# A change to a kernel

A Trainium2 kernel in raw Bass. Each change is traced through the code before it is run; then its result is given, and at the end why.

## The inputs

From the reference program:

~~~python
kernel_name = 'mk_cond_seq_d2_seqx_r2_47a4c6'
~~~

The reference program's inputs, by name, type and shape:

~~~text
x: float32 [8, 512, 512]
cond_2048: float32 [8, 1024]
mask_BxS_ik0: int32 [8, 512]
L0_cond_norm_scale: float32 [512]
L0_cond_norm_bias: float32 [512]
L0_cond_Wq: float32 [512, 512]
L0_cond_bq: float32 [512]
L0_cond_Wk: float32 [512, 512]
L0_cond_bk: float32 [512]
L0_cond_Wv: float32 [512, 512]
L0_cond_bv: float32 [512]
L0_cond_film_emb_W: float32 [1024, 1024]
L0_cond_film_emb_b: float32 [1024]
L0_cond_film_norm_scale: float32 [512]
L0_cond_film_norm_bias: float32 [512]
L0_cond_film_out_W: float32 [512, 512]
L0_cond_film_out_b: float32 [512]
L1_cond_ln1_g: float32 [512]
L1_cond_ln1_b: float32 [512]
L1_cond_Wqkv: float32 [512, 1536]
L1_cond_bqkv: float32 [1536]
L1_cond_Wproj: float32 [512, 512]
L1_cond_bproj: float32 [512]
L1_cond_W_ada: float32 [1024, 1536]
L1_cond_b_ada: float32 [1536]
L1_cond_W_in: float32 [512, 2048]
L1_cond_W_conv: float32 [1024, 1, 4]
L1_cond_b_conv: float32 [1024]
L1_cond_W_x: float32 [1024, 96]
L1_cond_W_dt: float32 [64, 1024]
L1_cond_b_dt: float32 [1024]
L1_cond_A_log: float32 [1024, 16]
L1_cond_D_param: float32 [1024]
L1_cond_W_out: float32 [1024, 512]
L1_cond_ln2_g: float32 [1024]
L1_cond_ln2_b: float32 [1024]
L1_cond_W_full: float32 [1024, 512]
L1_cond_b_full: float32 [512]
~~~

## The kernel

This version passes the check below. Parts that the changes do not touch are left out, as marked.

~~~python
from contextlib import ExitStack
import numpy as np
import concourse.bass as bass
from concourse import mybir
ALU = mybir.AluOpType
ACT = mybir.ActivationFunctionType
F32 = mybir.dt.float32
I32 = mybir.dt.int32
AX = mybir.AxisListType.X
P = 128
B, T, D, E = 8, 512, 512, 1024
TT, DC, EC = T // P, D // P, E // P
H0, DH0 = 16, 32
H1, DH1 = 8, 64
DI, N, RANK, TAPS = 1024, 16, 64, 4
IC = DI // P
XD = RANK + 2 * N
EPS = 1e-5
EXP_AND_LN = "natural_log_exp_and_others"
LN_NEAR_1 = "natural_log"
MASKED = -float(2 ** 100)
VECTORS = [
# ... lines 23 to 28 left out
COL, NCOL = {}, 0
# ... lines 30 to 33 left out
NCUR = VALID + TT
class Link:
    def __init__(self, eng, sem, per):
        self.eng, self.sem, self.per = eng, sem, per
    def begin(self, b, n=0):
        self.base, self.n = b * self.per, n
    def __call__(self, ins):
        ins.then_inc(self.sem, 1)
        self.n += 1
        self.eng.wait_ge(self.sem, self.base + self.n)
    def end(self):
        assert self.n == self.per, (self.n, self.per)
class Ring:
    def __init__(self, banks, full, emptied, uses):
        assert len(uses) % 2 == 0
        self.banks, self.full, self.emptied, self.uses = banks, full, emptied, uses
        self.names = [name for name, _ in uses]
    def bank(self, use):
        return self.banks[self.names.index(use) % 2]
    def at(self, b, use):
        return b * len(self.uses) + self.names.index(use) + 1
    def done(self, b, use):
        i = self.names.index(use)
        mine = [k for k, (_, e) in enumerate(self.uses) if e == self.uses[i][1]]
        return self.emptied[self.uses[i][1]], b * len(mine) + (mine.index(i) + 1)
    def wait_free(self, pe, b, use):
        i = self.names.index(use) - 2
        if i >= 0:
            pe.wait_ge(*self.done(b, self.names[i]))
        elif not (isinstance(b, int) and b == 0):
            mine = [k for k, (_, e) in enumerate(self.uses) if e == self.uses[i][1]]
            pe.wait_ge(self.emptied[self.uses[i][1]], b * len(mine) - (len(mine) - 1 - mine.index(len(self.uses) + i)))
def build(nc, a, out):
    ctx = ExitStack()
    with ctx:
        def sem(name, c=ctx):
            return c.enter_context(nc.semaphore(name))
        def sb(name, shape, dt=F32, c=ctx):
            return c.enter_context(nc.sbuf_tensor(name, shape, dt))
        x1_d = nc.dram_tensor("x1_d", (B, T, D), F32, kind="Internal").ap()
        xm_d = nc.dram_tensor("xm_d", (B, P, DC, T), F32, kind="Internal").ap()
        attn_d = nc.dram_tensor("attn_d", (B, T, D), F32, kind="Internal").ap()
        gate_d = nc.dram_tensor("gate_d", (B, D), F32, kind="Internal").ap()
        b_d = nc.dram_tensor("b_d", (B, N, T), F32, kind="Internal").ap()
        bank = [ctx.enter_context(nc.psum_tensor(f"bank{i}", [P, 512], F32)) for i in range(8)]
# ... lines 79 to 84 left out
        def col(name, c):
            return cols[:, COL[name] + c:COL[name] + c + 1]
        w_l0, w_l1 = sb("w_l0", [P, 4 * DC * D]), sb("w_l1", [P, 4 * DC * D])
        W, at = {}, 0
# ... lines 89 to 98 left out
        def load(eng, name):
            return eng.dma_start(W[name], a[name].rearrange("(c p) n -> p c n", p=P))
        with ExitStack() as early:
            X = sb("X", [P, TT, D], c=early)
# ... lines 103 to 105 left out
def setup(nc, a, bank, ident, cols, bq8, aneg, convw, per_batch, gate_d, X, load, arrived):
    ctx = ExitStack()
    with ctx:
        def sem(name):
            return ctx.enter_context(nc.semaphore(name))
        def sb(name, shape, dt=F32):
            return ctx.enter_context(nc.sbuf_tensor(name, shape, dt))
# ... lines 113 to 150 left out
            def _(pool):
                nc.gpsimd.memset(zeros[:], 0.0).then_inc(zeroed, 1)
                pool.wait_ge(zeroed, 1)
                nc.gpsimd.affine_select(out=ident[:], in_=zeros[:], compare_op=ALU.not_equal, fill=1.0, base=0,
                                        pattern=[[-1, P]], channel_multiplier=1).then_inc(ident_done, 1)
            @block.scalar
            def _(act):
                act.dma_start(aneg[:], a["L1_cond_A_log"].rearrange("(c p) n -> p c n", p=P)).then_inc(par_in, 16)
                act.dma_start(convw[:], a["L1_cond_W_conv"].rearrange("(c p) o k -> p c (o k)", p=P)).then_inc(par_in, 16)
                act.dma_start(wada[:], a["L1_cond_W_ada"].rearrange("(c p) n -> p c n", p=P)).then_inc(ada_in, 16)
                act.dma_start(ada_bias[:], a["L1_cond_b_ada"].rearrange("(o n) -> o n", o=1).to_broadcast([B, 3 * D])).then_inc(ada_in, 16)
                act.wait_ge(cond_in, 16)
                nc.scalar.activation(scond[:], cond[:], ACT.Silu).then_inc(silu_done, 1)
                act.wait_ge(par_in, 32)
                nc.scalar.activation(aneg[:], aneg[:], ACT.Exp).then_inc(a_exp, 1)
# ... lines 166 to 225 left out
def attend(nc, a, bank, ident, cols, col, bq8, per_batch, x1_d, xm_d, attn_d, X, W, load, arrived):
    ctx = ExitStack()
    with ctx:
        def sem(name):
            return ctx.enter_context(nc.semaphore(name))
        def sb(name, shape, dt=F32):
            return ctx.enter_context(nc.sbuf_tensor(name, shape, dt))
        wqkv, wproj = W["L1_cond_Wqkv"], W["L1_cond_Wproj"]
        bias = {k: sb(f"bias_{k}", [P, D]) for k in ("q", "v", "film", "v1", "proj")}
        H = sb("H", [P, TT, D])
        NT = sb("NT", [P, DC, T])
        KT = sb("KT", [P, DC, T])
        Q = sb("Q", [P, TT, D])
        QT = sb("QT", [P, DC, T])
        V = sb("V", [P, TT, D])
        ATT = sb("ATT", [P, DC, P])
# ... lines 242 to 248 left out
        XM = sb("XM", [P, DC, T])
        Q2, K2 = sb("Q2", [P, DC, T]), sb("K2", [P, DC, T])
        V2 = sb("V2", [P, TT, D])
        PR = sb("PR", [P, 2, TT, T])
        PT = sb("PT", [P, TT, T])
# ... lines 254 to 278 left out
        O_V, O_PV, O_P = 0, 4, 12
# ... lines 280 to 284 left out
        SLOTS = 1 + H1 * TT
        def l0_alone(l0, n):
            for g in range(SLOTS):
                l0(n, g)
# ... lines 289 to 291 left out
                def load_mask(n):
                    sp.wait_ge(mbias_done, n)
                    sp.dma_start(mask[:], a["mask_BxS_ik0"][bass.ds(n, 1), :].to_broadcast([P, T])).then_inc(mask_in, 16)
                def load_x(n):
                    stored, normed = sp.to_reg(n * 16), sp.to_reg(n * TT)
                    sp.wait_ge(x1_out, stored)
                    sp.wait_ge(x1hat, normed)
                    sp.dma_start(X[:], a["x"][n].rearrange("(t p) d -> p t d", p=P)).then_inc(x_in, 16)
                def store_l0(n):
                    sp.wait_ge(m1_done, n * M1 + M1)
                    sp.dma_start(x1_d[n].rearrange("(t p) d -> p t d", p=P), X[:]).then_inc(x1_out, 16)
                    sp.wait_ge(t1_done, n * T1 + T1)
                    sp.dma_start(xm_d[n], XM[:]).then_inc(xm_out, 16)
                def store_l1(b):
                    sp.wait_ge(o_done, b * O + O)
                    sp.dma_start(attn_d[b].rearrange("(t p) d -> p t d", p=P), H2[:]).then_inc(attn_out, 16)
# ... lines 308 to 343 left out
                def inv_std(n, i):
                    act.wait_ge(ln_var, n * 3 + i + 1)
                    nc.scalar.activation(rt[:], veps[:], ACT.Ln).then_inc(ln_ln, 1)
                    act.wait_ge(ln_ln, n * 3 + i + 1)
                    nc.scalar.activation(rs[:], rt[:], ACT.Exp, scale=-0.5).then_inc(ln_r0, 1)
# ... lines 349 to 399 left out
                    def probabilities(h, t):
                        act.wait_ge(smax, b * SC + h * TT + t + 1)
                        if h >= 2 and t == 0:
                            act.wait_ge(pt_full, b * PTN + (h - 1) * TT)
                        nc.scalar.activation(PR[:, h % 2, t, :], sc_bank[t % 2][:], ACT.Exp, bias=nsmax[:, h % 2, t:t + 1],
                                             accum_out=rsum[:, h, t:t + 1]).then_inc(pexp, 1)
# ... lines 406 to 427 left out
                def variance(src):
                    for t in range(TT):
                        last = nc.vector.bn_stats(stats[:, t, :], src[:, t, :])
                    link0(last)
                    nc.vector.memset(spare[:], 0.0)
                    for t in range(TT):
                        last = nc.vector.bn_aggr(mv[:, t, :], stats[:, t, :])
                    link0(last)
                    nc.vector.tensor_scalar(veps[:], mv[:, :, 1], EPS, None, ALU.add).then_inc(ln_var, 1)
                def norm(n, i, src, dst, ready):
                    dve.wait_ge(ln_r0, n * 3 + i + 1)
                    link0(nc.vector.tensor_tensor(rt[:], rs[:], rs[:], ALU.mult))
                    link0(nc.vector.scalar_tensor_tensor(out=rt[:], in0=rt[:], scalar=-0.5, in1=veps[:], op0=ALU.mult, op1=ALU.mult))
                    link0(nc.vector.scalar_tensor_tensor(out=rs[:], in0=rt[:], scalar=1.5, in1=rs[:], op0=ALU.add, op1=ALU.mult))
                    for t in range(TT):
                        nc.vector.tensor_scalar(dst[:, t, :], src[:, t, :], mv[:, t, 0:1], rs[:, t:t + 1],
                                                ALU.subtract, ALU.mult).then_inc(ready, 1)
                def l0_begin(n):
                    link0.begin(n)
                    dve.wait_ge(x_in, n * 16 + 16)
                    variance(X)
                    dve.wait_ge(t1_full, n * T1)
                    norm(n, 0, X, H, xhat)
# ... lines 451 to 521 left out
                    def score_max(h, t):
                        dve.wait_ge(sc_full, b * SC + h * TT + t + 1)
                        nc.vector.tensor_reduce(nsmax[:, h % 2, t:t + 1], sc_bank[t % 2][:], AX, ALU.max, negate=True).then_inc(smax, 1)
                    def head_out(h):
                        dve.wait_ge(pexp, b * SC + (h + 1) * TT)
                        link1(nc.vector.reciprocal(rrec[:, h, :], rsum[:, h, :]))
                        dve.wait_ge(o_full, b * O + O_PV + h + 1)
                        nc.vector.tensor_tensor(H2[:, :, h * DH1:(h + 1) * DH1],
                                                o_bank[:, 0:TT * DH1].rearrange("p (t d) -> p t d", d=DH1),
                                                rrec[:, h, :].unsqueeze(2).to_broadcast([P, TT, DH1]), ALU.mult).then_inc(o_done, 1)
# ... lines 532 to 563 left out
                def turn(dst, src, c):
                    for t in range(TT):
                        last = nc.tensor.transpose(dst[:, t * P:(t + 1) * P], src[:, t, c * P:(c + 1) * P], ident[:])
                    return last
                def product(dst, lhs, rhs):
                    for c in range(DC):
                        last = nc.tensor.matmul(dst[:], lhs(c), rhs(c), start=(c == 0), stop=(c == DC - 1))
                    return last
                def l0(n, g):
                    def m1_free(i):
                        pe.wait_ge(m1_done, n * M1 + max(i - 1, 0))
                    def turns(i):
                        pe.wait_ge(t1_done, n * T1 + i)
                    def t1_free(i):
                        pe.wait_ge(t1_done, n * T1 + max(i - 1, 0))
# ... lines 579 to 660 left out
                    def scores(h, t):
                        pe.wait_ge(pexp, b * SC + max(h * TT + t - 1, 0))
                        s = slice(h % 2 * DH1, h % 2 * DH1 + DH1)
                        nc.tensor.matmul(sc_bank[t % 2][:], Q2[s, h // 2, t * P:(t + 1) * P], K2[s, h // 2, :],
                                         start=True, stop=True).then_inc(sc_full, 1)
# ... lines 666 to 707 left out
def mix(nc, a, out, bank, ident, col, aneg, convw, x1_d, xm_d, attn_d, gate_d, b_d, W, load, arrived):
    ctx = ExitStack()
    with ctx:
        def sem(name):
            return ctx.enter_context(nc.semaphore(name))
        def sb(name, shape, dt=F32):
            return ctx.enter_context(nc.sbuf_tensor(name, shape, dt))
        HC, UC = IC // 2, IC // 4
        UNITS = 2 * N
        TURNED = (N + 1) * TT
        w_io, w_out, w_full = W["L1_cond_W_in"], W["L1_cond_W_out"], W["L1_cond_W_full"]
        w_x = sb("w_x", [P, IC, XD])
        w_dt = sb("w_dt", [RANK, DI])
        bias_full = sb("bias_full", [P, D])
        gate = sb("gate", [P, D])
        XM = sb("XM2", [P, DC, T])
        U = sb("U", [P, IC, T])
        G = sb("G", [P, IC, T])
        ZS = sb("ZS", [P, HC, T])
        delta = sb("delta", [P, IC, T])
        DU = sb("DU", [P, IC, T])
        brep = sb("brep", [P, 2, T])
        dA = sb("dA", [P, 2, UC, T])
        HS = sb("HS", [P, 2, HC, T])
        acc = sb("acc", [P, TT, HC * P])
        comb = sb("comb", [P, 2, 2 * D])
        e_abs, lnw = sb("e_abs", [P, T]), sb("lnw", [P, T])
        xdbl = sb("xdbl", [XD, T])
        C = sb("C", [P, TT, N])
# ... lines 737 to 740 left out
        attn_in, x1_in, out_done, brep_in = ([sem(f"{k}{i}") for i in range(2)] for k in ("attn_in", "x1_in", "out_done", "brep_in"))
        b_out = sem("b_out")
        conv0, conv_done, u_done = sem("conv0"), sem("conv_done"), sem("u_done")
        sp_abs, sp_exp, sp_w, sp_ln, du_done = sem("sp_abs"), sem("sp_exp"), sem("sp_w"), sem("sp_ln"), sem("du_done")
        zeroed, ud_done, g_done = sem("zeroed"), sem("ud_done"), sem("g_done")
        dA_done, scanned, dbu_done = sem("dA_done"), sem("scanned"), sem("dbu_done")
        yt_full, acc_done = sem("yt_full"), sem("acc_done")
        ln_var, ln_ln, ln_r0, chat = sem("ln2_var"), sem("ln2_ln"), sem("ln2_r0"), sem("chat")
        silu_done, out_ready = sem("silu2_done"), sem("out_ready")
        own_front, own_delta, own_tail = sem("front_dve"), sem("delta_dve"), sem("tail_dve")
        y_bank = bank[0:4]
        S_O, S_NORM, S_CT, S_F, S_OUT, EVERY = 2, 3, 4, 6, 7, 3
        S_DELTA1 = {1: 4, 4: 5, 7: 6, 10: 7}
        S_Z0, S_Z1 = {3: (0, 1), 13: (2, 3)}, {1: (4, 5), 2: (6, 7)}
        S_XR, S_XD = {4: (0, 1), 5: (2, 3), 6: (4, 5), 7: (6, 7)}, 9
        S_SILU_U = {7: (0, 1, 2, 3), 9: (4, 5, 6, 7)}
        S_DELTA0 = {10: 0, 11: 1, 12: 2, 13: 3}
        FRONT = range(min(S_XR), max(S_DELTA0) + 2)
        def s_out(t):
            return min(S_OUT + EVERY * t, N - 1)
        fv = Ring(bank[4:6], sem("fv_full"), {"act": sem("fv_act"), "dve": sem("fv_dve")},
                  [(f"xr{c}", "act") for c in range(IC)] + [("xd", "dve")] + [(f"dt{c}", "act") for c in range(4)] + [("C", "dve")]
                  + [(k, "act") for k in ("dt4", "z0", "z1", "dt5", "dt6", "dt7", "z2", "z3", "z4", "z5", "z6", "z7")])
        ta = Ring(bank[6:8], sem("ta_full"), {"act": sem("ta_act"), "dve": sem("ta_dve")},
                  [("o0", "dve"), ("c0a", "act"), ("c0b", "act"), ("o1", "dve"), ("f0", "dve"), ("c1a", "act"), ("c1b", "act"),
                   ("o2", "dve"), ("f1", "dve"), ("c2a", "act"), ("c2b", "act"), ("o3", "dve"), ("f2", "dve"), ("c3a", "act"),
                   ("c3b", "act"), ("f3", "dve")])
        def first(j):
            return isinstance(j, int) and j == 0
        with nc.Block() as block:
            @block.sync
            def _(sp):
                def load_xm(n):
                    sp.dma_start(XM[:], xm_d[n]).then_inc(xm_in, 16)
                def store_b(n):
                    sp.wait_ge(*fv.done(n, "xd"))
                    sp.dma_start(b_d[n], xdbl[RANK:RANK + N, :]).then_inc(b_out, 16)
                def load_row(j, b, n, new_batch):
                    used = None if first(j) and n < 2 else sp.to_reg(j * UNITS + 2 * n - 2)
                    if new_batch:
                        stored = sp.to_reg((b + 1) * 16)
                        sp.wait_ge(b_out, stored)
                    if used is not None:
                        sp.wait_ge(dbu_done, used)
                    sp.dma_start(brep[:, n % 2, :], b_d[b, n:n + 1, :].to_broadcast([P, T])).then_inc(brep_in[n % 2], 16)
                def load_attn(p, t):
                    sp.dma_start(comb[:, t % 2, D:2 * D], attn_d[p, t * P:(t + 1) * P, :]).then_inc(attn_in[t % 2], 16)
                def tail(p, g):
                    if g == 0:
                        sp.wait_ge(out_ready, p * TT)
                        sp.dma_start(gate[:], gate_d[bass.ds(p, 1), :].to_broadcast([P, D])).then_inc(gate_in, 16)
                        for t in range(2):
                            load_attn(p, t)
                    for t in range(TT):
                        if g == S_CT + EVERY * t:
                            sp.wait_ge(ta.full, ta.at(p, f"c{t}b"))
                            sp.dma_start(comb[:, t % 2, D:2 * D], x1_d[p, t * P:(t + 1) * P, :]).then_inc(x1_in[t % 2], 16)
                    for t in range(TT):
                        if g == s_out(t):
                            sp.wait_ge(out_ready, p * TT + t + 1)
                            sp.dma_start(out[p, t * P:(t + 1) * P, :], comb[:, t % 2, 0:D]).then_inc(out_done[t % 2], 16)
                            if t + 2 < TT:
                                load_attn(p, t + 2)
                def half0(b, p):
                    for g in range(N):
                        load_row(b * 2 + (g + 2) // N, b, (g + 2) % N, False)
                        if p is not None:
                            tail(p, g)
                def half1(b, n):
                    for g in range(N):
                        if g + 2 < N:
                            load_row(b * 2 + 1, b, g + 2, False)
                        elif n is not None:
                            load_row(n * 2, n, g + 2 - N, True)
                        if n is not None and g == max(S_Z1):
                            sp.wait_ge(fv.full, fv.at(b, "z7"))
                            load_xm(n)
                        if n is not None and g == S_XD:
                            store_b(n)
# ... lines 820 to 835 left out
            def _(pool):
                def half(j):
                    for n in range(N):
                        for s in range(2):
# ... lines 840 to 848 left out
                            nc.gpsimd.tensor_tensor(HS[:, n % 2, s * UC:(s + 1) * UC], DU[:, c:c + UC, :], brep[:, n % 2, :].unsqueeze(1).to_broadcast([P, UC, T]),
                                                    ALU.mult).then_inc(dbu_done, 1)
                def chunk(j, s):
                    return q * HC + s * UC
# ... lines 853 to 862 left out
            def _(act):
                def decay(j, q, n):
                    if n == 0:
                        act.wait_ge(du_done, j * HC + HC)
                    for s in range(2):
                        if not (first(j) and n == 0):
                            act.wait_ge(scanned, j * UNITS + 2 * n + s - 1)
                        for i in range(UC):
                            c = q * HC + s * UC + i
                            last = nc.scalar.activation(dA[:, s, i, 1:T], delta[:, c, 1:T], ACT.Exp, scale=aneg[:, c, n:n + 1])
                        last.then_inc(dA_done, 1)
                def softplus(n, c):
                    act.wait_ge(fv.full, fv.at(n, f"dt{c}"))
                    act.wait_ge(du_done, n * IC + c)
                    x, b_dt = fv.bank(f"dt{c}"), col("L1_cond_b_dt", c)
                    nc.scalar.activation(e_abs[:], x[:], ACT.Abs, bias=b_dt).then_inc(sp_abs, 1)
                    halves = 2 * n - 1 if c < HC else 2 * n
                    if not first(n):
                        act.wait_ge(dA_done, halves * UNITS)
                    nc.scalar.activation(delta[:, c, :], x[:], ACT.Relu, bias=b_dt).then_inc(fv.emptied["act"], 1)
                    act.wait_ge(sp_abs, n * IC + c + 1)
                    nc.scalar.activation(e_abs[:], e_abs[:], ACT.Exp, scale=-1.0).then_inc(sp_exp, 1)
                    act.wait_ge(sp_exp, n * IC + c + 1)
                    if not first(n):
                        act.wait_ge(dbu_done, halves * UNITS)
                    nc.scalar.activation(DU[:, c, :], e_abs[:], ACT.Identity, bias=1.0).then_inc(sp_w, 1)
                    act.preload_act_table_set(LN_NEAR_1)
                    nc.scalar.activation(lnw[:], e_abs[:], ACT.Ln, bias=1.0).then_inc(sp_ln, 1)
                    act.preload_act_table_set(EXP_AND_LN)
                def silu_z(b, c):
                    if c < HC:
                        act.wait_ge(g_done, b * IC)
                    else:
                        act.wait_ge(g_done, b * IC + (c - HC + 1))
                    act.wait_ge(fv.full, fv.at(b, f"z{c}"))
                    nc.scalar.activation(ZS[:, c % HC, :], fv.bank(f"z{c}")[:], ACT.Silu).then_inc(fv.emptied["act"], 1)
                def front(n, g):
                    if g in S_SILU_U:
                        for c in S_SILU_U[g]:
                            act.wait_ge(conv_done, n * IC + c + 1)
                            nc.scalar.activation(U[:, c, :], U[:, c, :], ACT.Silu).then_inc(u_done, 1)
                        act.preload_act_table_set(EXP_AND_LN)
                    if g - 1 in S_XR:
                        for c in S_XR[g - 1]:
                            if c == 0 and not first(n):
                                act.wait_ge(du_done, n * IC)
                                act.wait_ge(acc_done, (n * 2 - 1) * TURNED)
                            if c == HC and not first(n):
                                act.wait_ge(ud_done, n * HC)
                            act.wait_ge(fv.full, fv.at(n, f"xr{c}"))
                            if c < HC and not first(n):
                                act.wait_ge(dbu_done, (2 * n - 1) * UNITS)
                            if c >= HC:
                                act.wait_ge(conv_done, n * IC + c - HC + 1)
                            nc.scalar.activation(U[:, c, :], fv.bank(f"xr{c}")[:], ACT.Identity, scale=convw[:, c, TAPS - 1:TAPS],
                                                 bias=col("L1_cond_b_conv", c)).then_inc(conv0, 1)
                            nc.scalar.activation(DU[:, c % HC, :], fv.bank(f"xr{c}")[:], ACT.Identity).then_inc(fv.emptied["act"], 1)
                    if g - 1 in S_DELTA0:
                        softplus(n, S_DELTA0[g - 1])
                def tail(p, g):
                    for t in range(TT):
                        if g == S_NORM + EVERY * t:
                            act.wait_ge(ln_var, p * TT + t + 1)
                            nc.scalar.activation(rt[:, t:t + 1], veps[:, t:t + 1], ACT.Ln).then_inc(ln_ln, 1)
                            act.wait_ge(ln_ln, p * TT + t + 1)
                            nc.scalar.activation(rs[:, t:t + 1], rt[:, t:t + 1], ACT.Exp, scale=-0.5).then_inc(ln_r0, 1)
                        if g == S_CT + 1 + EVERY * t:
                            for k in range(2):
                                use = f"c{t}{'ab'[k]}"
                                act.wait_ge(ta.full, ta.at(p, use))
                                for i in range(DC):
                                    c = k * DC + i
                                    last = nc.scalar.activation(G[:, c, t * P:(t + 1) * P], ta.bank(use)[:, i * P:(i + 1) * P], ACT.Identity,
                                                                scale=col("L1_cond_ln2_g", c), bias=col("L1_cond_ln2_b", c))
                                last.then_inc(ta.emptied["act"], 1)
                    for t in range(TT):
                        if g == s_out(t):
                            act.wait_ge(*ta.done(p, f"f{t}"))
                            nc.scalar.activation(comb[:, t % 2, 0:D], comb[:, t % 2, 0:D], ACT.Silu).then_inc(silu_done, 1)
                            if g - 1 not in S_Z0:
                                act.preload_act_table_set(EXP_AND_LN)
                def half0(b, p):
                    for g in range(N):
                        if g + 1 < N:
                            decay(b * 2, 0, g + 1)
                        else:
                            decay(b * 2 + 1, 1, 0)
                        if p is not None:
                            tail(p, g)
                        if g - 1 in S_DELTA1:
                            softplus(b, S_DELTA1[g - 1])
                        for c in S_Z0.get(g - 1, ()):
                            silu_z(b, c)
                        if g - 1 in S_Z0:
                            act.preload_act_table_set(EXP_AND_LN)
                def half1(b, n):
                    act.preload_act_table_set(EXP_AND_LN)
                    for g in range(N):
                        if g + 1 < N:
                            decay(b * 2 + 1, 1, g + 1)
                        elif n is not None:
                            decay(n * 2, 0, 0)
                        if g == 0:
                            act.wait_ge(ta.full, b * len(ta.uses))
                            for c in range(HC, IC):
                                nc.scalar.activation(G[:, c, :], U[:, c, :], ACT.Identity, scale=col("L1_cond_D_param", c)).then_inc(ud_done, 1)
                        for c in S_Z1.get(g - 1, ()):
                            silu_z(b, c)
                        if g - 1 in S_Z1:
                            act.preload_act_table_set(EXP_AND_LN)
# ... lines 973 to 987 left out
            def _(dve):
# ... lines 989 to 991 left out
                def scan(j, n, s):
                    u = j * UNITS + 2 * n + s
                    dve.wait_ge(dA_done, u + 1)
                    dve.wait_ge(dbu_done, u + 1)
                    h = HS[:, n % 2, s * UC:(s + 1) * UC].rearrange("p i t -> p (i t)")
                    nc.vector.tensor_tensor_scan(h, dA[:, s].rearrange("p i t -> p (i t)"), h, 0.0, ALU.mult, ALU.add).then_inc(scanned, 1)
                def add(j, n):
                    for t in range(TT):
                        dve.wait_ge(yt_full, j * TURNED + n * TT + t + 1)
                        if n == 0:
                            nc.vector.tensor_scalar(acc[:, t, :], y_bank[t][:], C[:, t, n:n + 1], None, ALU.mult).then_inc(acc_done, 1)
                        else:
                            nc.vector.scalar_tensor_tensor(out=acc[:, t, :], in0=y_bank[t][:], scalar=C[:, t, n:n + 1], in1=acc[:, t, :],
                                                           op0=ALU.mult, op1=ALU.add).then_inc(acc_done, 1)
                def total(j, b, q):
                    for i in range(HC):
                        dve.wait_ge(yt_full, j * TURNED + N * TT + i + 1)
                        if q == 0:
                            nc.vector.scalar_tensor_tensor(out=G[:, i, :], in0=U[:, i, :], scalar=col("L1_cond_D_param", i),
                                                           in1=y_bank[i][:], op0=ALU.mult, op1=ALU.add).then_inc(acc_done, 1)
                        else:
                            dve.wait_ge(ud_done, b * HC + i + 1)
                            nc.vector.tensor_tensor(G[:, HC + i, :], y_bank[i][:], G[:, HC + i, :], ALU.add).then_inc(acc_done, 1)
                def gated(j, b, q):
                    for i in range(HC):
                        c = q * HC + i
                        dve.wait_ge(acc_done, j * TURNED + N * TT + i + 1)
                        dve.wait_ge(*fv.done(b, f"z{c}"))
                        nc.vector.tensor_tensor(G[:, c, :], G[:, c, :], ZS[:, i, :], ALU.mult).then_inc(g_done, 1)
                def finish_delta(n, c):
                    dve.wait_ge(sp_w, n * IC + c + 1)
                    link_delta(nc.vector.scalar_tensor_tensor(out=DU[:, c, :], in0=DU[:, c, :], scalar=1.0, in1=e_abs[:],
                                                              op0=ALU.subtract, op1=ALU.subtract))
                    dve.wait_ge(sp_ln, n * IC + c + 1)
                    link_delta(nc.vector.tensor_tensor(lnw[:], lnw[:], DU[:, c, :], ALU.subtract))
                    dve.wait_ge(*fv.done(n, f"dt{c}"))
                    link_delta(nc.vector.tensor_tensor(delta[:, c, :], lnw[:], delta[:, c, :], ALU.add))
                    nc.vector.tensor_tensor(DU[:, c, :], delta[:, c, :], U[:, c, :], ALU.mult).then_inc(du_done, 1)
                def front(n, g):
                    if g == min(S_XR):
                        link_front.begin(n)
                        link_delta.begin(n)
                    for c in S_XR.get(g - 1, ()):
                        dve.wait_ge(conv0, n * IC + c + 1)
                        dve.wait_ge(*fv.done(n, f"xr{c}"))
                        for k in range(TAPS - 1):
                            lag = TAPS - 1 - k
# ... lines 1039 to 1044 left out
                    if g == S_XD:
                        dve.wait_ge(fv.full, fv.at(n, "xd"))
                        dve.wait_ge(b_out, n * 16)
                        nc.vector.tensor_copy(xdbl[:], fv.bank("xd")[0:XD, :]).then_inc(fv.emptied["dve"], 1)
                    if g - 1 in S_DELTA0:
                        finish_delta(n, S_DELTA0[g - 1])
                def copy_C(b):
                    dve.wait_ge(fv.full, fv.at(b, "C"))
                    nc.vector.tensor_copy(C[:], fv.bank("C")[:, 0:TT * XD].rearrange("p (t x) -> p t x", x=XD)[:, :, RANK + N:XD]).then_inc(
                        fv.emptied["dve"], 1)
                    dve.wait_ge(*fv.done(b, "C"))
                def tail(p, g):
                    if g == 0:
                        link_tail.begin(p)
                        dve.wait_ge(gate_in, p * 16 + 16)
                    for t in range(TT):
                        tile = comb[:, t % 2, :]
                        if g == S_O + EVERY * t:
                            dve.wait_ge(ta.full, ta.at(p, f"o{t}"))
                            dve.wait_ge(out_done[t % 2], (p * (TT // 2) + t // 2) * 16)
                            nc.vector.tensor_copy(tile[:, 0:D], ta.bank(f"o{t}")[:]).then_inc(ta.emptied["dve"], 1)
                            dve.wait_ge(attn_in[t % 2], (p * (TT // 2) + t // 2) * 16 + 16)
                            nc.vector.bn_stats(stats[:, t, 1, :], tile[:, D:2 * D])
                            dve.wait_ge(*ta.done(p, f"o{t}"))
                            link_tail(nc.vector.bn_stats(stats[:, t, 0, :], tile[:, 0:D]))
                            nc.vector.memset(spare[:], 0.0)
                            link_tail(nc.vector.bn_aggr(mv[:, t, :], stats[:, t].rearrange("p s k -> p (s k)")))
                            nc.vector.tensor_scalar(veps[:, t:t + 1], mv[:, t, 1:2], EPS, None, ALU.add).then_inc(ln_var, 1)
                        if g == S_NORM + EVERY * t:
                            r, x, v = rs[:, t:t + 1], rt[:, t:t + 1], veps[:, t:t + 1]
                            dve.wait_ge(ln_r0, p * TT + t + 1)
                            link_tail(nc.vector.tensor_tensor(x, r, r, ALU.mult))
                            link_tail(nc.vector.scalar_tensor_tensor(out=x, in0=x, scalar=-0.5, in1=v, op0=ALU.mult, op1=ALU.mult))
                            link_tail(nc.vector.scalar_tensor_tensor(out=r, in0=x, scalar=1.5, in1=r, op0=ALU.add, op1=ALU.mult))
                            nc.vector.tensor_scalar(tile, tile, mv[:, t, 0:1], r, ALU.subtract, ALU.mult).then_inc(chat, 1)
                        if g == S_F + EVERY * t:
                            dve.wait_ge(ta.full, ta.at(p, f"f{t}"))
                            nc.vector.tensor_tensor(tile[:, 0:D], ta.bank(f"f{t}")[:], bias_full[:], ALU.add).then_inc(ta.emptied["dve"], 1)
                    for t in range(TT):
                        if g == s_out(t):
                            tile = comb[:, t % 2, :]
                            dve.wait_ge(silu_done, p * TT + t + 1)
                            link_tail(nc.vector.tensor_tensor(tile[:, 0:D], tile[:, 0:D], gate[:], ALU.mult))
                            dve.wait_ge(x1_in[t % 2], (p * (TT // 2) + t // 2) * 16 + 16)
                            nc.vector.tensor_tensor(tile[:, 0:D], tile[:, 0:D], tile[:, D:2 * D], ALU.add).then_inc(out_ready, 1)
                            if t == TT - 1:
                                link_tail.end()
                def half0(b, p):
# ... lines 1093 to 1095 left out
                    for g in range(N):
                        for s in range(2):
                            if g + 1 < N:
                                scan(b * 2, g + 1, s)
                            else:
                                scan(b * 2 + 1, 0, s)
                        add(b * 2, g)
                        if g == min(S_DELTA1):
                            link_delta.begin(b, 3 * HC)
                        if g - 1 in S_DELTA1:
                            finish_delta(b, S_DELTA1[g - 1])
                        if p is not None:
                            if g == 0:
# ... lines 1109 to 1111 left out
                def half1(b, n):
                    total(b * 2, b, 0)
                    for g in range(N):
                        for s in range(2):
                            if g + 1 < N:
                                scan(b * 2 + 1, g + 1, s)
                            elif n is not None:
                                scan(n * 2, 0, s)
                        add(b * 2 + 1, g)
                        if g == 0:
                            gated(b * 2, b, 0)
                        if n is not None:
                            front(n, g)
                for s in range(2):
                    nc.vector.memset(dA[:, s, :, 0:1], 0.0).then_inc(zeroed, 1)
# ... lines 1127 to 1142 left out
            def _(pe):
                def product(dst, lhs, rhs, chunks, of):
                    for c in chunks:
                        last = nc.tensor.matmul(dst, lhs(c), rhs(c), start=(c == 0), stop=(c == of - 1))
                    return last
                def turn(j, n):
                    pe.wait_ge(scanned, j * UNITS + 2 * n + 2)
                    for t in range(TT):
                        if n:
                            pe.wait_ge(acc_done, j * TURNED + (n - 1) * TT + t + 1)
                        elif not first(j):
                            pe.wait_ge(acc_done, j * TURNED - HC + t + 1)
                        for i in range(HC):
                            last = nc.tensor.transpose(y_bank[t][:, i * P:(i + 1) * P], HS[:, n % 2, i, t * P:(t + 1) * P], ident[:])
                        last.then_inc(yt_full, 1)
                def total(j):
                    pe.wait_ge(acc_done, j * TURNED + N * TT)
                    for i in range(HC):
                        for t in range(TT):
                            last = nc.tensor.transpose(y_bank[i][:, t * P:(t + 1) * P], acc[:, t, i * P:(i + 1) * P], ident[:])
                        last.then_inc(yt_full, 1)
                def z(b, c):
                    fv.wait_free(pe, b, f"z{c}")
                    product(fv.bank(f"z{c}")[:], lambda k: w_io[:, k, DI + c * P:DI + (c + 1) * P], lambda k: XM[:, k, :],
                            range(DC), DC).then_inc(fv.full, 1)
                def dt(n, c):
                    fv.wait_free(pe, n, f"dt{c}")
                    nc.tensor.matmul(fv.bank(f"dt{c}")[:], w_dt[:, c * P:(c + 1) * P], xdbl[0:RANK, :], start=True, stop=True).then_inc(fv.full, 1)
                def turn_C(b):
                    fv.wait_free(pe, b, "C")
                    for t in range(TT):
                        last = nc.tensor.transpose(fv.bank("C")[:, t * XD:(t + 1) * XD], xdbl[:, t * P:(t + 1) * P], ident[0:XD, 0:XD])
                    last.then_inc(fv.full, 1)
                def front(n, g):
                    for c in S_XR.get(g, ()):
# ... lines 1178 to 1180 left out
                        product(fv.bank(f"xr{c}")[:], lambda k: w_io[:, k, c * P:(c + 1) * P], lambda k: XM[:, k, :],
                                range(DC), DC).then_inc(fv.full, 1)
                    if g == S_XD:
                        pe.wait_ge(u_done, (n + 1) * IC)
                        fv.wait_free(pe, n, "xd")
                        product(fv.bank("xd")[0:XD, :], lambda k: w_x[:, k, :], lambda k: U[:, k, :], range(IC), IC).then_inc(fv.full, 1)
                    if g in S_DELTA0:
                        if S_DELTA0[g] == 0:
                            pe.wait_ge(*fv.done(n, "xd"))
                        dt(n, S_DELTA0[g])
                def tail(p, g):
                    for t in range(TT):
                        if g == S_CT + EVERY * t:
                            pe.wait_ge(chat, p * TT + t + 1)
                            for k in range(2):
                                use = f"c{t}{'ab'[k]}"
                                ta.wait_free(pe, p, use)
                                for i in range(DC):
                                    c = k * DC + i
                                    last = nc.tensor.transpose(ta.bank(use)[:, i * P:(i + 1) * P], comb[:, t % 2, c * P:(c + 1) * P], ident[:])
                                last.then_inc(ta.full, 1)
                    for t in range(TT):
                        if g == S_O + EVERY * t:
                            if t == 0:
                                pe.wait_ge(g_done, (p + 1) * IC)
                            ta.wait_free(pe, p, f"o{t}")
                            product(ta.bank(f"o{t}")[:], lambda c: G[:, c, t * P:(t + 1) * P], lambda c: w_out[:, c, :],
                                    range(IC), IC).then_inc(ta.full, 1)
                        if g == S_F + EVERY * t:
                            ta.wait_free(pe, p, f"f{t}")
                            for k in range(2):
                                pe.wait_ge(*ta.done(p, f"c{t}{'ab'[k]}"))
                                last = product(ta.bank(f"f{t}")[:], lambda c: G[:, c, t * P:(t + 1) * P], lambda c: w_full[:, c, :],
                                               range(k * DC, (k + 1) * DC), 2 * DC)
                            last.then_inc(ta.full, 1)
                def half0(b, p):
                    turn_C(b)
                    if p is not None:
                        total(b * 2 - 1)
                    for g in range(N):
                        turn(b * 2, g)
                        if p is not None:
                            tail(p, g)
                        if g in S_DELTA1:
                            dt(b, S_DELTA1[g])
                        for c in S_Z0.get(g, ()):
                            z(b, c)
                def half1(b, n):
                    total(b * 2)
                    for g in range(N):
                        turn(b * 2 + 1, g)
                        for c in S_Z1.get(g, ()):
                            z(b, c)
                        if n is not None:
                            front(n, g)
# ... lines 1236 to 1249 left out
_INS = ["x", "cond_2048", "mask_BxS_ik0"] + ["L0_cond_" + k for k in (
# ... lines 1251 to 1253 left out
def kernel(**inputs):
# ... lines 1255 to 1260 left out
    for name in _INS:
        v = _np.ascontiguousarray(inputs[name])
        arrays[f"in_{name}"] = v
        aps[name] = nc.dram_tensor(f"in_{name}", v.shape, _mybir.dt.from_np(v.dtype), kind="ExternalInput").ap()
    out = nc.dram_tensor("out", (B, T, D), F32, kind="ExternalOutput").ap()
# ... lines 1266 to 1269 left out
~~~

## The check

Each version is built for the chip and then run in the instruction-level simulator with its race detector on. The run must end, and the outputs must be finite and agree with the reference within bounds. A version can fail by a data race, a semaphore race, a deadlock, NaN or inf, wrong values, a read of memory that it has not written, or a refusal by the build. The simulator fills memory that was never written with NaN and refuses most reads of bytes that still belong to an earlier tile.

## Change 1, to the kernel above

~~~diff
--- before.py
+++ after.py
@@ -715,6 +715,7 @@
         HC, UC = IC // 2, IC // 4
         UNITS = 2 * N
         TURNED = (N + 1) * TT
+        ADDED = (N - 1) * TT + HC
         w_io, w_out, w_full = W["L1_cond_W_in"], W["L1_cond_W_out"], W["L1_cond_W_full"]
         w_x = sb("w_x", [P, IC, XD])
         w_dt = sb("w_dt", [RANK, DI])
@@ -744,7 +745,7 @@
         sp_abs, sp_exp, sp_w, sp_ln, du_done = sem("sp_abs"), sem("sp_exp"), sem("sp_w"), sem("sp_ln"), sem("du_done")
         zeroed, ud_done, g_done = sem("zeroed"), sem("ud_done"), sem("g_done")
         dA_done, scanned, dbu_done = sem("dA_done"), sem("scanned"), sem("dbu_done")
-        yt_full, acc_done = sem("yt_full"), sem("acc_done")
+        yt_full, sum_begun, acc_done = sem("yt_full"), sem("sum_begun"), sem("acc_done")
         ln_var, ln_ln, ln_r0, chat = sem("ln2_var"), sem("ln2_ln"), sem("ln2_r0"), sem("chat")
         silu_done, out_ready = sem("silu2_done"), sem("out_ready")
         own_front, own_delta, own_tail = sem("front_dve"), sem("delta_dve"), sem("tail_dve")
@@ -762,8 +763,8 @@
                   [(f"xr{c}", "act") for c in range(IC)] + [("xd", "dve")] + [(f"dt{c}", "act") for c in range(4)] + [("C", "dve")]
                   + [(k, "act") for k in ("dt4", "z0", "z1", "dt5", "dt6", "dt7", "z2", "z3", "z4", "z5", "z6", "z7")])
         ta = Ring(bank[6:8], sem("ta_full"), {"act": sem("ta_act"), "dve": sem("ta_dve")},
-                  [("o0", "dve"), ("c0a", "act"), ("c0b", "act"), ("o1", "dve"), ("f0", "dve"), ("c1a", "act"), ("c1b", "act"),
-                   ("o2", "dve"), ("f1", "dve"), ("c2a", "act"), ("c2b", "act"), ("o3", "dve"), ("f2", "dve"), ("c3a", "act"),
+                  [("o0", "act"), ("c0a", "act"), ("c0b", "act"), ("o1", "act"), ("f0", "dve"), ("c1a", "act"), ("c1b", "act"),
+                   ("o2", "act"), ("f1", "dve"), ("c2a", "act"), ("c2b", "act"), ("o3", "act"), ("f2", "dve"), ("c3a", "act"),
                    ("c3b", "act"), ("f3", "dve")])
         def first(j):
             return isinstance(j, int) and j == 0
@@ -889,6 +890,11 @@
                     act.preload_act_table_set(LN_NEAR_1)
                     nc.scalar.activation(lnw[:], e_abs[:], ACT.Ln, bias=1.0).then_inc(sp_ln, 1)
                     act.preload_act_table_set(EXP_AND_LN)
+                def set_sum(j, b):
+                    act.wait_ge(*fv.done(b, "C"))
+                    for t in range(TT):
+                        act.wait_ge(yt_full, j * TURNED + t + 1)
+                        nc.scalar.activation(acc[:, t, :], y_bank[t][:], ACT.Identity, scale=C[:, t, 0:1]).then_inc(sum_begun, 1)
                 def silu_z(b, c):
                     if c < HC:
                         act.wait_ge(g_done, b * IC)
@@ -906,7 +912,7 @@
                         for c in S_XR[g - 1]:
                             if c == 0 and not first(n):
                                 act.wait_ge(du_done, n * IC)
-                                act.wait_ge(acc_done, (n * 2 - 1) * TURNED)
+                                act.wait_ge(acc_done, (n * 2 - 1) * ADDED)
                             if c == HC and not first(n):
                                 act.wait_ge(ud_done, n * HC)
                             act.wait_ge(fv.full, fv.at(n, f"xr{c}"))
@@ -921,6 +927,10 @@
                         softplus(n, S_DELTA0[g - 1])
                 def tail(p, g):
                     for t in range(TT):
+                        if g == S_O + EVERY * t:
+                            act.wait_ge(out_done[t % 2], (p * (TT // 2) + t // 2) * 16)
+                            act.wait_ge(ta.full, ta.at(p, f"o{t}"))
+                            nc.scalar.activation(comb[:, t % 2, 0:D], ta.bank(f"o{t}")[:], ACT.Identity).then_inc(ta.emptied["act"], 1)
                         if g == S_NORM + EVERY * t:
                             act.wait_ge(ln_var, p * TT + t + 1)
                             nc.scalar.activation(rt[:, t:t + 1], veps[:, t:t + 1], ACT.Ln).then_inc(ln_ln, 1)
@@ -947,6 +957,8 @@
                             decay(b * 2, 0, g + 1)
                         else:
                             decay(b * 2 + 1, 1, 0)
+                        if g == 0:
+                            set_sum(b * 2, b)
                         if p is not None:
                             tail(p, g)
                         if g - 1 in S_DELTA1:
@@ -963,6 +975,7 @@
                         elif n is not None:
                             decay(n * 2, 0, 0)
                         if g == 0:
+                            set_sum(b * 2 + 1, b)
                             act.wait_ge(ta.full, b * len(ta.uses))
                             for c in range(HC, IC):
                                 nc.scalar.activation(G[:, c, :], U[:, c, :], ACT.Identity, scale=col("L1_cond_D_param", c)).then_inc(ud_done, 1)
@@ -998,11 +1011,8 @@
                 def add(j, n):
                     for t in range(TT):
                         dve.wait_ge(yt_full, j * TURNED + n * TT + t + 1)
-                        if n == 0:
-                            nc.vector.tensor_scalar(acc[:, t, :], y_bank[t][:], C[:, t, n:n + 1], None, ALU.mult).then_inc(acc_done, 1)
-                        else:
-                            nc.vector.scalar_tensor_tensor(out=acc[:, t, :], in0=y_bank[t][:], scalar=C[:, t, n:n + 1], in1=acc[:, t, :],
-                                                           op0=ALU.mult, op1=ALU.add).then_inc(acc_done, 1)
+                        nc.vector.scalar_tensor_tensor(out=acc[:, t, :], in0=y_bank[t][:], scalar=C[:, t, n:n + 1], in1=acc[:, t, :],
+                                                       op0=ALU.mult, op1=ALU.add).then_inc(acc_done, 1)
                 def total(j, b, q):
                     for i in range(HC):
                         dve.wait_ge(yt_full, j * TURNED + N * TT + i + 1)
@@ -1015,7 +1025,7 @@
                 def gated(j, b, q):
                     for i in range(HC):
                         c = q * HC + i
-                        dve.wait_ge(acc_done, j * TURNED + N * TT + i + 1)
+                        dve.wait_ge(acc_done, j * ADDED + (N - 1) * TT + i + 1)
                         dve.wait_ge(*fv.done(b, f"z{c}"))
                         nc.vector.tensor_tensor(G[:, c, :], G[:, c, :], ZS[:, i, :], ALU.mult).then_inc(g_done, 1)
                 def finish_delta(n, c):
@@ -1060,9 +1070,6 @@
                     for t in range(TT):
                         tile = comb[:, t % 2, :]
                         if g == S_O + EVERY * t:
-                            dve.wait_ge(ta.full, ta.at(p, f"o{t}"))
-                            dve.wait_ge(out_done[t % 2], (p * (TT // 2) + t // 2) * 16)
-                            nc.vector.tensor_copy(tile[:, 0:D], ta.bank(f"o{t}")[:]).then_inc(ta.emptied["dve"], 1)
                             dve.wait_ge(attn_in[t % 2], (p * (TT // 2) + t // 2) * 16 + 16)
                             nc.vector.bn_stats(stats[:, t, 1, :], tile[:, D:2 * D])
                             dve.wait_ge(*ta.done(p, f"o{t}"))
@@ -1099,7 +1106,8 @@
                                 scan(b * 2, g + 1, s)
                             else:
                                 scan(b * 2 + 1, 0, s)
-                        add(b * 2, g)
+                        if g:
+                            add(b * 2, g)
                         if g == min(S_DELTA1):
                             link_delta.begin(b, 3 * HC)
                         if g - 1 in S_DELTA1:
@@ -1117,7 +1125,8 @@
                                 scan(b * 2 + 1, g + 1, s)
                             elif n is not None:
                                 scan(n * 2, 0, s)
-                        add(b * 2 + 1, g)
+                        if g:
+                            add(b * 2 + 1, g)
                         if g == 0:
                             gated(b * 2, b, 0)
                         if n is not None:
@@ -1148,15 +1157,17 @@
                 def turn(j, n):
                     pe.wait_ge(scanned, j * UNITS + 2 * n + 2)
                     for t in range(TT):
-                        if n:
-                            pe.wait_ge(acc_done, j * TURNED + (n - 1) * TT + t + 1)
+                        if n == 1:
+                            pe.wait_ge(sum_begun, j * TT + t + 1)
+                        elif n:
+                            pe.wait_ge(acc_done, j * ADDED + (n - 2) * TT + t + 1)
                         elif not first(j):
-                            pe.wait_ge(acc_done, j * TURNED - HC + t + 1)
+                            pe.wait_ge(acc_done, j * ADDED - HC + t + 1)
                         for i in range(HC):
                             last = nc.tensor.transpose(y_bank[t][:, i * P:(i + 1) * P], HS[:, n % 2, i, t * P:(t + 1) * P], ident[:])
                         last.then_inc(yt_full, 1)
                 def total(j):
-                    pe.wait_ge(acc_done, j * TURNED + N * TT)
+                    pe.wait_ge(acc_done, j * ADDED + (N - 1) * TT)
                     for i in range(HC):
                         for t in range(TT):
                             last = nc.tensor.transpose(y_bank[i][:, t * P:(t + 1) * P], acc[:, t, i * P:(i + 1) * P], ident[:])
~~~

### Trace

1. The diff in order.
- `ADDED = (N - 1) * TT + HC` = 15*4+4 = 64, beside `TURNED` = 68.
- New semaphore `sum_begun`.
- `ta` ring: o0..o3 move from "dve" to "act" (banks 6 and 7).
- New `set_sum` on ScalarE: reads y_bank[t] and C, writes acc, increments `sum_begun`.
- `front` on ScalarE: the acc_done target uses ADDED.
- ScalarE `tail`: copies o{t} into comb[:, t%2, 0:D], with the out_done wait.
- `set_sum` called at g == 0 of both halves.
- VectorE `add` loses its n == 0 form; `gated` target changes; the o{t} copy and its two waits leave VectorE; `add` is skipped at g == 0.
- PE `turn` and `total` targets change.

2. Counts of acc_done. Per j, VectorE now increments for n = 1..15 (60) and in `total` (4), which is 64 = ADDED.
- `turn(j,2)`, t=0 waits j*64+1, the first increment of add(j,1).
- `turn(j,15)`, t=3 waits j*64+52+4 = j*64+56, the last of add(j,14).
- `total(j)` waits j*64+60, the end of add(j,15).
- `turn(j,0)` waits j*64-4+t+1, item t of total(j-1).
- `gated` waits j*64+60+i+1, item i of total(j).
- `front` with n=1 waits 64, all of total(0), which has read U[:, 0:4].

Each target names the intended increment.

3. Is VectorE's first add ordered after ScalarE's write of acc? `add(j,1)` waits only on `yt_full` at j*68+4+t+1. PE gives that increment after `pe.wait_ge(sum_begun, j * TT + t + 1)`, and its matmuls complete in program order. The chain is ScalarE write, sum_begun, transpose, yt_full, VectorE read. The same wait keeps PE from overwriting y_bank[t] while ScalarE reads it, so bank 0..3 has no collision there.

4. Can `set_sum(j)` overwrite acc while PE's `total(j-1)` still reads it? `act.wait_ge(yt_full, j * TURNED + t + 1)` is met by turn(j,0), issued after total(j-1) on PE. PE completes in order, so those reads are over. VectorE's add(j-1,15) finished before total(j-1) began, by the j*64+60 style wait. VectorE's reads of y_bank in total(j-1) are over too, since turn(j,0) waits on them item by item.

5. Who writes C before `scale=C[:, t, 0:1]`? copy_C on VectorE, incrementing fv's "dve". The two dve uses per batch are xd and C, so `fv.done(b,"C")` is 2b+2; for b=0 it is 2, reached only after the copy. Could copy_C(b+1) overwrite C under ScalarE's read in set_sum(2b+1)? copy_C waits fv.full for "C", from turn_C(b+1). PE issues that after turn(2b+1,1), which waited on sum_begun. VectorE's later adds still read C behind its own copy. No gap remains here.

6. Operands. Activation Identity reads PSUM fp32 and writes SBUF fp32 with a [P,1] fp32 scale; the form stands in `front`. The Trainium skill's ScalarE page lists identity and copy as filler in every table set, so the active set does not matter. No buffer grows.

7. Ring order for "act" in `ta`. Its list is o0,c0a,c0b,o1,c1a,c1b,o2,c2a,c2b,o3,c3a,c3b, twelve per batch. ScalarE issues o at g = 2,5,8,11 and c at 5,8,11,14. At g=5 the t loop meets t=0 (c0a,c0b) before t=1 (o1). At g=8 it is c1 then o2, at g=11 c2 then o3, at g=14 c3. The issue order equals the list. VectorE keeps f0..f3, four per batch. For p=1, `wait_free` of o0 looks at c3b: 12-(11-11) = 12, correct; c0a looks at f3: 4-0 = 4, correct. c0b waits p*12+1, the o0 copy.

8. comb hazards. o0 overwrites comb[:, 0, 0:D]; `out_done[0]` at p*32 covers both earlier stores. o2 waits (p*2+1)*16, the store of t=0 at SP g=7. o1 and o3 are alike, with the store of t=1 at g=10. VectorE's bn_stats of 0:D follows `dve.wait_ge(*ta.done(p, f"o{t}"))`, now the ScalarE count. The earlier bn_stats reads D:2D behind attn_in, disjoint from ScalarE's write. The norm's write of the whole tile is later on VectorE. Increments of out_done stay one in flight per slot, because a later store needs out_ready, which follows the copy that waited.

9. Does set_sum stall a cycle in half0? ScalarE has already issued decay(2b,0,1). It needs turn(2b,0), which needs scan(2b,0), decay(2b,0,0) from the preceding phase, total(2b-1) on PE, and VectorE's total(2b-1). The printed part of that total needs ud_done, issued in the previous half1. None needs a later ScalarE instruction. In half1, turn(2b+1,0) needs add(2b,15), scan(2b+1,0) and VectorE's total(2b), fed by decay(2b+1,1,0) at half0 g=15. VectorE's gated(2b) needs z0..z3, issued in half0 at g=4 and 14. ud_done is only delayed, and its reader is at the next half.

10. Can the moved o copy close a cycle with softplus? At VectorE g=5, finish_delta(b,5) precedes `tail` and waits on softplus, which ScalarE issues after its own tail with c0 and o1. ScalarE's c0 needs PE g=4, hence chat from VectorE g=3. o1 needs PE g=5: turn(j,5), from scan and add at VectorE g=4, and c0a emptied, issued just before. Nothing needs VectorE g=5. At g=2, o0 needs g_done and turn(j,2), both before VectorE g=2 provided gated sits at g=0; that line is left out. At g=8, o2 also needs the store after VectorE g=7, whose silu is ScalarE g=7. At g=11 the store is that of g=10. All sources are earlier.

11. Unseen: Pool's waits, the starts of VectorE half0, the drains after the loop, and whether any hidden line counts acc_done in the old unit. No printed line shows such a use. One semaphore is added; the total cannot be formed.

12. Weighing: no fault follows from the printed lines. The riskiest new access is VectorE's add(j,1) reading acc written by ScalarE; `pe.wait_ge(sum_begun, j * TT + t + 1)` ahead of the transpose that raises yt_full closes it. The forecast is that the version passes, with the remaining doubt in hidden waits.

Verdict before the run: it passes the check (chance of passing: 88 in 100).

### Result

The version passed the check.

## Why change 1 passed

A near version failed with a semaphore race:

~~~text
SemaphoreRace: Activation (I-4831) increments semaphore 191:acc_done from 68 to 69 and is not ordered after PE (I-8317)'s wait for it >= 66, which can be met by DVE (I-6176) (incremented it to 66) and also by this update: on hardware the wait may pass after either.
~~~

From that version to this one (the hunks that bear on the fault; 2 others are left out):

~~~diff
--- before.py
+++ after.py
@@ -716,4 +716,5 @@
         UNITS = 2 * N
         TURNED = (N + 1) * TT
+        ADDED = (N - 1) * TT + HC
         w_io, w_out, w_full = W["L1_cond_W_in"], W["L1_cond_W_out"], W["L1_cond_W_full"]
         w_x = sb("w_x", [P, IC, XD])
@@ -745,5 +746,5 @@
         zeroed, ud_done, g_done = sem("zeroed"), sem("ud_done"), sem("g_done")
         dA_done, scanned, dbu_done = sem("dA_done"), sem("scanned"), sem("dbu_done")
-        yt_full, acc_done = sem("yt_full"), sem("acc_done")
+        yt_full, sum_begun, acc_done = sem("yt_full"), sem("sum_begun"), sem("acc_done")
         ln_var, ln_ln, ln_r0, chat = sem("ln2_var"), sem("ln2_ln"), sem("ln2_r0"), sem("chat")
         silu_done, out_ready = sem("silu2_done"), sem("out_ready")
@@ -894,5 +895,5 @@
                     for t in range(TT):
                         act.wait_ge(yt_full, j * TURNED + t + 1)
-                        nc.scalar.activation(acc[:, t, :], y_bank[t][:], ACT.Identity, scale=C[:, t, 0:1]).then_inc(acc_done, 1)
+                        nc.scalar.activation(acc[:, t, :], y_bank[t][:], ACT.Identity, scale=C[:, t, 0:1]).then_inc(sum_begun, 1)
                 def silu_z(b, c):
                     if c < HC:
@@ -1157,13 +1158,15 @@
                     pe.wait_ge(scanned, j * UNITS + 2 * n + 2)
                     for t in range(TT):
-                        if n:
-                            pe.wait_ge(acc_done, j * TURNED + (n - 1) * TT + t + 1)
+                        if n == 1:
+                            pe.wait_ge(sum_begun, j * TT + t + 1)
+                        elif n:
+                            pe.wait_ge(acc_done, j * ADDED + (n - 2) * TT + t + 1)
                         elif not first(j):
-                            pe.wait_ge(acc_done, j * TURNED - HC + t + 1)
+                            pe.wait_ge(acc_done, j * ADDED - HC + t + 1)
                         for i in range(HC):
                             last = nc.tensor.transpose(y_bank[t][:, i * P:(i + 1) * P], HS[:, n % 2, i, t * P:(t + 1) * P], ident[:])
                         last.then_inc(yt_full, 1)
                 def total(j):
-                    pe.wait_ge(acc_done, j * TURNED + N * TT)
+                    pe.wait_ge(acc_done, j * ADDED + (N - 1) * TT)
                     for i in range(HC):
                         for t in range(TT):
~~~

The rule comes from the message: a wait must not be reachable by another increment that is ordered neither after the wait nor after the increments that the wait counts. The most fragile place is `turn(1,0)` on PE. It must not overwrite `y_bank[t]` before VectorE's `total(0)` has read item t.

In the near version, ScalarE's `set_sum` also raised `acc_done`, so each j counted 4 + 60 + 4 = 68. PE waited `j * TURNED - HC + t + 1`, which is 65, 66, 67, 68 for j = 1. `set_sum(1)` at t = 0 waits only for `yt_full` 69. PE gives that after its wait for 65 and its transposes into bank 0, while its wait for 66 may still be pending. ScalarE's increment could then stand in for VectorE's second item of `total(0)`, and PE would write bank 1 under that read. The message names this wait, >= 66, and the Activation increment from 68 to 69. Mapping its instruction ids to these calls is likely, from the values.

Here `set_sum` raises `sum_begun`, and only the n = 1 turn waits on it. The printed increments of `acc_done` are all VectorE's, 64 per j, and `pe.wait_ge(acc_done, j * ADDED - HC + t + 1)` asks for 61 to 64 at j = 1. VectorE's queue is strict FIFO by the skill page, so each value has one source. The chip is not run.

The trace in hindsight. The forecast was right. Steps 2 and 4 decided it: 60 + 4 = 64 increments of `acc_done` per j, all from VectorE, and `turn(j,0)` waiting item by item on `total(j-1)`. The trace never asked what a second incrementing engine would do to those waits. It named the read of acc in `add(j,1)` as riskiest, rather than the bank reuse in `turn(j,0)`. One step is false in part, without effect on the forecast: step 9 says that the reader of `ud_done` is at the next half, but ScalarE's `front` also waits on it, with `act.wait_ge(ud_done, n * HC)` at c == HC; that count is raised at g == 0 of the half before batch n, ahead of the wait. Step 10's order of `finish_delta` before VectorE's tail, and step 10's place for `gated`, rested on left-out lines, as did step 11's doubts. The result settles in the simulator the doubt about hidden waits in the old unit; the chip is not run.

To carry over. When some increments of a counting semaphore move to another engine, check whether the new engine's next increment can arrive while a wait for the old engine's last ones is pending, with nothing ordering it after those last ones. If so, give it its own semaphore and recount every wait.
